# A change to a kernel

A Trainium2 kernel in raw Bass. Each change is traced through the code before it is run; then its result is given, and at the end why.

## The inputs

From the reference program:

~~~python
kernel_name = 'mk_decoder_postln_d2_seqx_r4_f9ab96'
~~~

The reference program's inputs, by name, type and shape:

~~~text
x: float32 [32, 256, 256]
ctx_1024: float32 [32, 256, 256]
mask_BxS2_bf1: bool [32, 256]
L0_attn_Wq: float32 [256, 1024]
L0_attn_bq: float32 [1024]
L0_attn_Wk: float32 [256, 1024]
L0_attn_bk: float32 [1024]
L0_attn_Wv: float32 [256, 1024]
L0_attn_bv: float32 [1024]
L0_attn_Wo: float32 [1024, 256]
L0_attn_bo: float32 [256]
L0_xattn_igate_w: float32 [8, 768]
L0_xattn_igate_b: float32 [8]
L0_xattn_fgate_w: float32 [8, 768]
L0_xattn_fgate_b: float32 [8]
L0_xattn_out_w: float32 [256]
L0_ffn_w_gate: float32 [1024, 256]
L0_ffn_w_up: float32 [1024, 256]
L0_ffn_w_down: float32 [256, 1024]
L1_attn_norm_w: float32 [256]
L1_attn_norm_b: float32 [256]
L1_attn_in_w: float32 [256, 1024]
L1_attn_in_b: float32 [1024]
L1_attn_conv_w: float32 [512, 4]
L1_attn_conv_b: float32 [512]
L1_attn_bc_w: float32 [512, 32]
L1_attn_bc_b: float32 [32]
L1_attn_dtr_w: float32 [512, 16]
L1_attn_dtr_b: float32 [16]
L1_attn_dt_w: float32 [16, 512]
L1_attn_dt_b: float32 [512]
L1_attn_out_w: float32 [512, 256]
L1_attn_out_b: float32 [256]
L1_xattn_Wq: float32 [256, 256]
L1_xattn_bq: float32 [256]
L1_xattn_Wkv: float32 [256, 512]
L1_xattn_bkv: float32 [512]
L1_xattn_Wp: float32 [256, 256]
L1_xattn_bp: float32 [256]
L1_ffn_weight: float32 [256, 256]
~~~

## The kernel

This version passes the check below. Parts that the changes do not touch are left out, as marked.

~~~python
from contextlib import ExitStack
import numpy as np
import concourse.bass as bass
from concourse import mybir
B, S, D = 32, 256, 256
P = 128
TB, KC = S // P, D // P
SLOTS = 2
TURNS = B // SLOTS
AH, AD = 16, 64
POOL = 4
INNER = AH * AD
IC = INNER // P
HC = AH * POOL
MH, MD = 8, 32
FI = 1024
FC = FI // P
CH, CB = 512, 4
NS = 16
TAPS = 4
XH, XD = 16, 16
QB = 4
EPS = 1e-5
MAGIC = 1.5 * 2.0 ** 23
NEG = -1e30
LNS = 7
K_DVE = 190
def constants():
    f = np.float32
    tok = np.arange(S).reshape(TB, P).T
    ident = np.eye(P, dtype=f)
    pool = np.zeros((P, TB, POOL), f)
    pool[:, :, 0] = tok == 0
    for c in range(1, POOL):
        pool[:, :, c] = ((tok > 64 * (c - 1)) & (tok <= 64 * c)) / 64.0
    seen = 64 * np.arange(POOL)[None, None, None, :] <= tok[:, :, None, None]
    amask = np.where(np.broadcast_to(seen, (P, TB, AH, POOL)), 0.0, NEG).astype(f)
    sel = np.zeros((32, 32, P), f)
    sel[np.arange(32), np.arange(32), :] = 1.0
    maxrow = np.zeros((XH, QB, P), f)
    for h in range(XH):
        maxrow[h, h // 4, 32 * (h % 4) + 16] = 1.0
    ones17 = np.zeros((1, P), f)
    ones17[0, 17::32] = 1.0
    krow = np.zeros((P, 1), f)
    krow[16::32] = 1.0
    qrow = np.zeros((P, 1), f)
    qrow[17::32] = 1.0
    return {"c_ident": ident, "c_pool": pool.reshape(P, -1), "c_amask": amask.reshape(P, -1),
            "c_sel": sel.reshape(32, -1), "c_maxrow": maxrow.reshape(XH, -1), "c_ones17": ones17,
            "c_krow": krow, "c_qrow": qrow}
def build(nc, a, out):
    f32, bf16 = mybir.dt.float32, mybir.dt.bfloat16
    ALU, ACT, AX = mybir.AluOpType, mybir.ActivationFunctionType, mybir.AxisListType
    MUL, ADD, SUB, MAX, MIN = ALU.mult, ALU.add, ALU.subtract, ALU.max, ALU.min
    V, T, G, A = nc.vector, nc.tensor, nc.gpsimd, nc.scalar
    keys_d = nc.dram_tensor("keys_d", (B, P, KC * HC), f32, kind="Internal").ap()
    kbias_d = nc.dram_tensor("kbias_d", (B, HC), f32, kind="Internal").ap()
    vals_d = nc.dram_tensor("vals_d", (B, AH, POOL, D), f32, kind="Internal").ap()
    ctx = ExitStack()
    with ctx:
        ctx.enter_context(nc.allow_non_contiguous_dma(reason="small vectors of the prologue"))
        def sb(name, shape, dt=f32):
            return ctx.enter_context(nc.sbuf_tensor(name, shape, dt))
        def sem(name):
            return ctx.enter_context(nc.semaphore(name))
        PS = ctx.enter_context(nc.psum_tensor("PS", [P, 8, 512], f32))
        ident = sb("ident", [P, P])
        identb = sb("identb", [P, P], bf16)
        amask = sb("amask", [P, TB * HC])
        sel = sb("sel", [32, 32, P])
# ... lines 72 to 75 left out
        chmean = sb("chmean", [P, NS])
# ... lines 77 to 94 left out
        cw = sb("cw", [P, CB, TAPS])
        cb = sb("cb", [P, CB])
        bcdW = sb("bcdW", [P, CB, 64])
        bcdb = sb("bcdb", [64, 1])
        dtW = sb("dtW", [64, CH])
        dtb = sb("dtb", [P, CB])
        moW = sb("moW", [P, CB, D])
        wq4 = sb("wq4", [P, KC, QB, P])
        wk4 = sb("wk4", [P, KC, QB, P])
        qb4 = sb("qb4", [P, QB])
        kb4 = sb("kb4", [P, QB])
        Wv = sb("Wv", [P, KC, D])
        Wp = sb("Wp", [P, KC, D])
# ... lines 108 to 136 left out
        with ExitStack() as early:
            def tmp(name, shape, dt=f32):
                return early.enter_context(nc.sbuf_tensor(name, shape, dt))
            XG = 4
            NX = B // XG
# ... lines 142 to 169 left out
            def _(g):
                for t in (bcdW, wq4, wk4, qb4, kb4, gw, bcdb):
                    G.memset(t[:], 0.0)
                for t in (onesm, onesrow, ones8):
                    G.memset(t[:], 1.0)
                G.memset(chmean[:], 1.0 / CH)
                G.memset(mhalf[:], -0.5).then_inc(tiles_set, 1)
                for k in range(NX):
                    if k >= 2:
                        g.wait_ge(pooled, k - 1)
                    g.dma_start(xall[:, k % 2], a_tok[:, XG * k:XG * (k + 1)]).then_inc(x_loaded[k % 2], 16)
            @block.sync
            def _(sp):
                sp.wait_ge(tiles_set, 1)
                def load(dst, src):
                    loads[0] += 1
                    sp.dma_start(dst, src).then_inc(w_loaded, 16)
                def row(name, lo=0, n=D):
                    return a[name][lo:lo + n].rearrange("(a n) -> a n", a=1).broadcast_to([P, n])
                def col(name):
                    return a[name].rearrange("(p a) -> p a", a=1)
# ... lines 191 to 196 left out
                for t, n in ((bqT, "L0_attn_bq"), (bkT, "L0_attn_bk"), (bvT, "L0_attn_bv"), (inb, "L1_attn_in_b"),
                             (cb, "L1_attn_conv_b"), (dtb, "L1_attn_dt_b")):
                    load(t[:], a[n].rearrange("(k p) -> p k", p=P))
                load(amask[:], a["c_amask"])
                load(sel[:], a["c_sel"].rearrange("p (n m) -> p n m", n=32))
                load(maxrow[:], a["c_maxrow"].rearrange("p (n m) -> p n m", n=QB))
                load(ones17[:], a["c_ones17"])
                load(krow[:], a["c_krow"])
                load(qrow[:], a["c_qrow"])
                for t, n in ((bo_b, "L0_attn_bo"), (ob_b, "L1_attn_out_b"), (bp_b, "L1_xattn_bp"),
                             (hw_b, "L0_xattn_out_w")):
                    load(t[:], row(n))
                load(bv_b[:], row("L1_xattn_bkv", D))
                load(gw[0:MH, :], a["L0_xattn_igate_w"])
                load(gw[32:32 + MH, :], a["L0_xattn_fgate_w"])
                load(igb[:], col("L0_xattn_igate_b"))
                load(fgb[32:32 + MH, :], col("L0_xattn_fgate_b"))
                load(nwb[:, 0, :], a["L1_attn_norm_w"].rearrange("(k p) -> p k", p=P))
# ... lines 215 to 246 left out
            def _(pe):
# ... lines 248 to 267 left out
                for m in range(4):
                    W = (Wk, Wva)[m // 2]
# ... lines 270 to 315 left out
                for n in range(3):
# ... lines 317 to 320 left out
                    for half in range(2):
                        if n:
                            pe.wait_ge(tern_kept, 2 * n - 1 + half)
                        at = 2048 * (1 + half)
                        for q in range(FC):
# ... lines 326 to 332 left out
            def _(act):
                act.wait_ge(w_loaded, 16 * loads[0])
                for q in range(4):
                    act.wait_ge(wq_turned, q + 1)
                    A.activation(WqT[:, 2 * q:2 * q + 2, :],
                                 PS[:, 1 + q, :].rearrange("p (u n) -> p u n", u=2), ACT.Copy).then_inc(wq_kept, 1)
                for m in range(4):
                    act.wait_ge(kv_made, m + 1)
# ... lines 341 to 362 left out
                for r in range(IC):
                    act.wait_ge(vals_made, r + 1)
                    at = 1 + 2 * (r % 2)
                    A.activation(valsT[:, 2 * r:2 * r + 2, :], PS[:, at:at + 2, 0:D], ACT.Copy).then_inc(vals_kept, 1)
                for n in range(3):
                    for half in range(2):
                        act.wait_ge(tern_turned, 2 * n + half + 1)
                        at = 2048 * (1 + half)
                        src = banks16[:, at:at + FI]
# ... lines 372 to 378 left out
            def _(dve):
                count = [0]
                def link(ins):
                    count[0] += 1
                    ins.then_inc(pro_dve, 1)
                    dve.wait_ge(pro_dve, count[0])
                dve.wait_ge(tiles_set, 1)
                dve.wait_ge(w_loaded, 16 * loads[0])
                dve.wait_ge(pooled, NX)
                V.tensor_copy(sumT[:], PS[:, 0, 0:KC * P].rearrange("p (k n) -> p k n", k=KC)).then_inc(sum_kept, 1)
                V.tensor_copy(identb[:], ident[:])
                link(V.tensor_scalar(sg1[:], sgr[:], 0.0, -1.0, ALU.is_lt, MUL))
                V.scalar_tensor_tensor(sg1[:], sgr[:], 0.0, sg1[:], ALU.is_gt, ADD).then_inc(sign_made, 1)
                V.tensor_tensor(kb4[:], kb4[:], krow[:].broadcast_to([P, QB]), ADD)
                V.tensor_tensor(qb4[:], qb4[:], qrow[:].broadcast_to([P, QB]), ADD)
                V.tensor_scalar(cw[:], cw[:], 0.5, None, MUL)
                V.tensor_scalar(cb[:], cb[:], 0.5, None, MUL)
                dve.wait_ge(gates_turned, 1)
# ... lines 397 to 403 left out
                for n in range(3):
                    dve.wait_ge(raw_loaded, 16 * (n + 1))
                    V.tensor_reduce(wsum[:, n:n + 1], wraw[:], axis=AX.X, op=ADD,
                                    apply_absolute_value=True).then_inc(mean_summed, 1)
                    dve.wait_ge(mean_summed_all, n + 1)
                    link(V.tensor_scalar(wsc[:, n:n + 1], PS[:, 7, 0:1], 1.0 / (FI * D), 1e-5, MUL, MAX))
# ... lines 410 to 415 left out
                    dve.wait_ge(tern_made, n + 1)
        def pair(name, shape, dt=f32):
            return [sb(f"{name}{s}", shape, dt) for s in range(SLOTS)]
        xin = pair("xin", [P, TB, D])
# ... lines 420 to 427 left out
        X = pair("X", [P, TB, D])
        XB = pair("XB", [P, TB, D])
        R = pair("R", [P, TB, D])
        stats = pair("stats", [P, TB, 6])
        mv = pair("mv", [P, TB, 2])
        rstd = pair("rstd", [P, TB])
        small = pair("small", [P, 8, TB])
        arena = [sb(f"arena{s}", [P, 12 * 1024]) for s in range(SLOTS)]
        def carve(s, at, *dims):
            n = int(np.prod(dims))
            flat = arena[s][:, at:at + n]
            if len(dims) == 1:
                return flat
            names = " ".join("abcd"[:len(dims)])
            return flat.rearrange(f"p ({names}) -> p {names}", **dict(zip("abcd", dims)))
        SC = [carve(s, 0, TB, AH, POOL) for s in range(SLOTS)]
        AM = [carve(s, 128, TB, AH) for s in range(SLOTS)]
        AT = [carve(s, 256, S) for s in range(SLOTS)]
        FX = [carve(s, 0, S) for s in range(SLOTS)]
        FA = [carve(s, 256, S) for s in range(SLOTS)]
        LF = [carve(s, 512, S) for s in range(SLOTS)]
        CS = [carve(s, 768, S) for s in range(SLOTS)]
        GM = [carve(s, 1024, 2, S) for s in range(SLOTS)]
        RM = [carve(s, 1536, S) for s in range(SLOTS)]
        GT = [carve(s, 1792, 2, TB, MH) for s in range(SLOTS)]
        EM = [carve(s, 1824, TB, MH) for s in range(SLOTS)]
        NR = [carve(s, 1840, TB, MH) for s in range(SLOTS)]
        HM = [carve(s, 1856, TB * MH) for s in range(SLOTS)]
        HV = [carve(s, 1872, TB * MH) for s in range(SLOTS)]
        VA = [carve(s, 1888, TB, MH, MD + 1) for s in range(SLOTS)]
        HH = [carve(s, 2416, TB, MH, MD) for s in range(SLOTS)]
        HQ = [carve(s, 2928, TB, MH, MD) for s in range(SLOTS)]
        DC = [carve(s, 3440, MH, 384) for s in range(SLOTS)]
        CC = [carve(s, 6512, MH, 384) for s in range(SLOTS)]
        QF = [carve(s, 0, TB, D) for s in range(SLOTS)]
        QB16 = [carve(s, 512, 256).bitcast(bf16).rearrange("p (t n) -> p t n", t=TB) for s in range(SLOTS)]
        QT16 = [carve(s, 768, 256).bitcast(bf16).rearrange("p (k n) -> p k n", k=KC) for s in range(SLOTS)]
        TH = [carve(s, 1024, FI) for s in range(SLOTS)]
# ... lines 466 to 468 left out
        PADDED = S + TAPS - 1
        XP = [carve(s, 0, CB, PADDED) for s in range(SLOTS)]
        XC = [carve(s, 1040, CB, S) for s in range(SLOTS)]
        XA = [carve(s, 2064, CB, S) for s in range(SLOTS)]
        ZG = [carve(s, 3088, CB, S) for s in range(SLOTS)]
        DT = [carve(s, 4112, CB, S) for s in range(SLOTS)]
        BCR = [carve(s, 5136, S) for s in range(SLOTS)]
        AB = [[carve(s, 5392 + 1024 * k, CB, S) for k in range(2)] for s in range(SLOTS)]
        BX = [carve(s, 7440, CB, S) for s in range(SLOTS)]
        HS = [carve(s, 8464, CB, S) for s in range(SLOTS)]
        YC = [[carve(s, 9488 + 1024 * k, CB, S) for k in range(2)] for s in range(SLOTS)]
        Q4 = [carve(s, 0, QB, S) for s in range(SLOTS)]
        K4 = [carve(s, 1024, QB, S) for s in range(SLOTS)]
        VX = [carve(s, 2048, TB, XH, XD + 1) for s in range(SLOTS)]
        MX = [carve(s, 2592, TB, XH) for s in range(SLOTS)]
        MT = [carve(s, 2624, S) for s in range(SLOTS)]
        PT = [[carve(s, 2880 + 512 * k, TB, S) for k in range(2)] for s in range(SLOTS)]
        OR = [carve(s, 3904, TB, XH) for s in range(SLOTS)]
        AO = [carve(s, 3936, TB, XH, XD) for s in range(SLOTS)]
        def bank(s, k, n=1):
            return PS[:, 4 * s + k, :] if n == 1 else PS[:, 4 * s + k:4 * s + k + n, :].rearrange("p b n -> p (b n)")
        def sems(*names):
            return [sem(n) for n in names]
        x_in = [sem(f"x_in{s}") for s in range(SLOTS)]
# ... lines 493 to 513 left out
        (x4_ready, x4_turned, x4_kept, q4_made, k4_made, q4_kept, k4_kept, v_made, vx_made, mneg_made, s_made,
         mx_made, mx_turned, mt_kept, mt_placed, q4_full, st_made, pt_made, xo_made, ao_made, ao_turned, ao_kept,
         xp_made, xp_res) = sems(
            "x4_ready", "x4_turned", "x4_kept", "q4_made", "k4_made", "q4_kept", "k4_kept", "v_made", "vx_made",
            "mneg_made", "s_made", "mx_made", "mx_turned", "mt_kept", "mt_placed", "q4_full", "st_made", "pt_made",
            "xo_made", "ao_made", "ao_turned", "ao_kept", "xproj_made", "xproj_res")
        x5_ready, x5_turned, x5_kept, y_made, y_ready = sems("x5_ready", "x5_turned", "x5_kept", "y_made", "y_ready")
        pads_set = sem("pads_set")
        passed = sem("passed")
        x3_ready = sem("x3_ready")
        dve_chain, act_chain, pool_chain = sem("dve_chain"), sem("act_chain"), sem("pool_chain")
        Y = pair("Y", [P, TB, D])
        PAIR = range(SLOTS)
        def once(eng, what, i, s):
            eng.wait_ge(what, i * SLOTS + (s + 1))
        def nth(eng, what, i, per_turn, n):
            eng.wait_ge(what, i * per_turn + n)
        def settled(eng):
            eng.sem_inc(passed, 1)
        block = ctx.enter_context(nc.Block())
        x_seq = a["x"].rearrange("b (t p) d -> b p t d", p=P)
        c_seq = a["ctx_1024"].rearrange("b (t p) d -> b p t d", p=P)
        y_seq = out.rearrange("b (t p) d -> b p t d", p=P)
        XLOADS, CLOADS = 4 * 16, 2 * 16
        @block.sync
        def _(sp):
            def load_x(s, b):
                sp.dma_start(xin[s][:], x_seq[b]).then_inc(x_in[s], 16)
                sp.dma_start(keys[s][:], keys_d[b].rearrange("p (k n) -> p k n", k=KC)).then_inc(x_in[s], 16)
                sp.dma_start(kbias[s][:], kbias_d[b].rearrange("(a n) -> a n", a=1)).then_inc(x_in[s], 16)
                sp.dma_start(vals[s][:], vals_d[b].rearrange("h c n -> (h c) n")).then_inc(x_in[s], 16)
            def load_c(s, b):
                sp.dma_start(cin[s][:], c_seq[b]).then_inc(c_in[s], 16)
                sp.dma_start(mrow[s][:], a["mask"][b].rearrange("(a n) -> a n", a=1)).then_inc(c_in[s], 16)
            def store(s, b, i):
                once(sp, y_ready, i, s)
                settled(sp)
                sp.dma_start(y_seq[b], Y[s][:]).then_inc(y_out[s], 16)
# ... lines 552 to 575 left out
        def _(g):
            with g.Fori(0, TURNS) as i:
                def pow_half(s, k):
                    nth(g, ln_var, i, LNS * SLOTS, SLOTS * k + s + 1)
                    G.tensor_tensor(rstd[s][:], rstd[s][:], mhalf[:, 0:TB], ALU.pow).then_inc(ln_rstd, 1)
                def add_bias(s, src, bias):
                    for tb in range(TB):
                        last = G.tensor_tensor(XB[s][:, tb, :], src[s][:, tb, :], bias[:], ADD)
                    last.then_inc(x_added, 1)
# ... lines 585 to 611 left out
                for s in PAIR:
                    G.memset(XP[s][:, :, 0:TAPS - 1], 0.0)
                    for k in range(2):
                        last = G.memset(AB[s][k][:, :, 0:1], 0.0)
                    last.then_inc(pads_set, 1)
                for s in PAIR:
                    once(g, x3_ready, i, s)
                    add_bias(s, X, ob_b)
                for s in PAIR:
                    pow_half(s, 3)
                for s in PAIR:
                    pow_half(s, 4)
                for s in PAIR:
                    once(g, x4_ready, i, s)
                    add_bias(s, X, bp_b)
                for s in PAIR:
                    pow_half(s, 5)
# ... lines 629 to 631 left out
        def _(act):
            K_ACT = 2 * SLOTS
            with act.Fori(0, TURNS) as i:
                count = [0]
                def link(ins):
                    count[0] += 1
                    ins.then_inc(act_chain, 1)
                    act.wait_ge(act_chain, i * K_ACT + count[0])
                def keep(dst, ps, made, kept, s, n=1):
                    once(act, made, i, s)
                    A.activation(dst, ps, ACT.Copy).then_inc(kept, 1)
                def turned(s, k=0):
                    return bank(s, k).rearrange("p (k n) -> p k n", k=KC)
# ... lines 645 to 648 left out
                for s in PAIR:
                    once(act, sc_less_max, i, s)
                    A.activation(SC[s], SC[s], ACT.Exp).then_inc(sc_exp, 1)
                for s in PAIR:
                    keep(AT[s][0:HC, :], bank(s, 2)[0:HC, 0:S], att_turned, att_kept, s)
# ... lines 654 to 660 left out
                for s in PAIR:
                    once(act, gm_turned, i, s)
                    ps = bank(s, 1)[:, 256:256 + 4 * MH].rearrange("p (g t h) -> p g t h", g=2, t=TB)
                    A.activation(GT[s], ps, ACT.Copy)
                    A.activation(EM[s], ps[:, 1], ACT.Exp, scale=-1.0).then_inc(em_made, 1)
                for s in PAIR:
                    once(act, em_made, i, s)
# ... lines 668 to 676 left out
                for s in PAIR:
                    once(act, q_turned, i, s)
                    A.activation(QT16[s], bank(s, 0).bitcast(bf16)[:, 0:KC * S].rearrange("p (k n) -> p k n", k=KC),
                                 ACT.Copy).then_inc(q_kept, 1)
                for tb in range(TB):
                    for s in PAIR:
                        nth(act, gu_made, i, TB * SLOTS, SLOTS * tb + s + 1)
                        A.activation(TH[s], bank(s, 0, 2), ACT.Tanh, scale=small[s][:, 2, tb:tb + 1]).then_inc(th_made, 1)
                for s in PAIR:
                    once(act, p2_scaled, i, s)
# ... lines 687 to 690 left out
                for tb in range(TB):
                    for s in PAIR:
                        nth(act, r_turned, i, TB * SLOTS, SLOTS * tb + s + 1)
                        A.activation(RT16[s][:, :, tb * P:(tb + 1) * P],
                                     bank(s, tb).bitcast(bf16).rearrange("p (q n) -> p q n", q=FC),
                                     ACT.Copy).then_inc(r_kept, 1)
                for s in PAIR:
                    once(act, n_turned, i, s)
# ... lines 699 to 709 left out
                for s in PAIR:
                    once(act, z_half, i, s)
                    A.activation(YC[s][0], ZG[s], ACT.Tanh).then_inc(z_tanh, 1)
                for s in PAIR:
                    once(act, xc_made, i, s)
                    A.activation(XA[s], XC[s], ACT.Tanh).then_inc(xc_tanh, 1)
                for s in PAIR:
                    once(act, bcd_made, i, s)
                    A.activation(BCR[s][0:48], bank(s, 2)[0:48, 0:S], ACT.Identity, bias=bcdb[0:48, :]).then_inc(bcd_kept, 1)
                A.preload_act_table_set("natural_log_exp_and_others")
                for s in PAIR:
                    once(act, dt_low, i, s)
                    A.activation(DT[s], DT[s], ACT.Exp).then_inc(dt_soft, 1)
                    nth(act, dt_soft, i, 2 * SLOTS, 2 * s + 1)
                    A.activation(DT[s], DT[s], ACT.Ln, bias=1.0).then_inc(dt_soft, 1)
                for s in PAIR:
                    once(act, dt_made, i, s)
                    for n in range(NS):
                        if n >= 2:
                            nth(act, yc_made, i, NS * SLOTS, NS * s + n - 1)
                        A.activation(AB[s][n % 2][:, :, 1:], DT[s][:, :, 1:], ACT.Exp,
                                     scale=-float(n + 1)).then_inc(ab_made, 1)
                for s in PAIR:
                    keep(xT[s][:], turned(s), x4_turned, x4_kept, s)
                for s in PAIR:
                    once(act, q4_made, i, s)
                    for q in range(QB):
                        last = A.activation(Q4[s][:, q, :], bank(s, 2, 2)[:, q * S:(q + 1) * S], ACT.Identity,
# ... lines 738 to 746 left out
                for s in PAIR:
                    for h in range(XH):
# ... lines 749 to 751 left out
                        A.activation(PT[s][h % 2], bank(s, h % 2).rearrange("p (t n) -> p t n", t=TB), ACT.Exp,
                                     scale=XD ** -0.5).then_inc(pt_made, 1)
                for s in PAIR:
                    keep(xT[s][:], turned(s), ao_turned, ao_kept, s)
# ... lines 756 to 759 left out
        def _(pe):
            with pe.Fori(0, TURNS) as i:
                def turn(s, src, made, k=0):
                    for kc in range(KC):
                        for tb in range(TB):
                            last = T.transpose(bank(s, k)[:, kc * S + tb * P:kc * S + (tb + 1) * P],
                                               src[:, tb, kc * P:(kc + 1) * P], ident[:])
                    last.then_inc(made, 1)
                def product(dst, lhs, rhs, n):
                    for k in range(n):
                        last = T.matmul(dst, lhs(k), rhs(k), start=(k == 0), stop=(k == n - 1))
                    return last
                def toks(tb):
                    return slice(tb * P, (tb + 1) * P)
                for s in PAIR:
# ... lines 775 to 826 left out
                for s in PAIR:
                    once(pe, em_made, i, s)
                    def scores(h):
                        rows, kc = slice(MD * (h % 4), MD * (h % 4) + MD), h // 4
                        if h >= 2:
                            nth(pe, cc_made, i, MH * SLOTS, MH * s + h - 1)
                        T.matmul(bank(s, h % 2)[:, 0:S], cT[s][rows, kc, 0:P], xT[s][rows, kc, :], start=True, stop=True)
                        T.matmul(bank(s, h % 2)[:, S:S + P], cT[s][rows, kc, P:S], xT[s][rows, kc, P:S],
                                 start=True, stop=True).then_inc(qk_made, 1)
                    scores(0)
                    scores(1)
# ... lines 838 to 896 left out
                for s in PAIR:
                    once(pe, bcd_kept, i, s)
                    once(pe, z_half, i, s)
                    for c in range(CB):
                        last = T.matmul(bank(s, 0, 2)[:, c * S:(c + 1) * S], dtW[32:48, c * P:(c + 1) * P],
                                        BCR[s][32:48], start=True, stop=True)
                    last.then_inc(dt_raw, 1)
                for s in PAIR:
                    once(pe, dt_made, i, s)
                    product(bank(s, 3)[0:NS, 0:S], lambda c: chmean[:], lambda c: DT[s][:, c, :], CB).then_inc(dtm_made, 1)
                for s in PAIR:
                    once(pe, u_made, i, s)
                    def cast(n):
                        dst = bank(s, 2 + n % 2)
                        T.matmul(dst[:, 0:S], sel[:, n, :], BCR[s][0:32], start=True, stop=True)
                        T.matmul(dst[:, S:], sel[:, NS + n, :], BCR[s][0:32], start=True, stop=True).then_inc(bc_cast, 1)
                    cast(0)
                    cast(1)
                    for n in range(NS):
                        nth(pe, yc_made, i, NS * SLOTS, NS * s + n + 1)
                        if n + 2 < NS:
                            cast(n + 2)
                        for half in range(2):
                            last = T.matmul(bank(s, half), ident[:],
                                            YC[s][n % 2][:, 2 * half:2 * half + 2, :].rearrange("p c n -> p (c n)"),
                                            start=(n == 0), stop=(n == NS - 1))
                        last.then_inc(y_summed, 1)
                for s in PAIR:
                    once(pe, g_made, i, s)
                    for tb in range(TB):
                        last = product(bank(s, 2)[:, tb * D:(tb + 1) * D], lambda c: XA[s][:, c, toks(tb)],
                                       lambda c: moW[:, c, :], CB)
                    last.then_inc(mo_made, 1)
                for s in PAIR:
# ... lines 931 to 977 left out
                    def shifted(h):
                        rows = slice(32 * (h % 4), 32 * (h % 4) + 32)
                        if h >= 2:
                            nth(pe, pt_made, i, XH * SLOTS, XH * s + h - 1)
                        for sb_ in range(TB):
                            last = T.matmul(bank(s, h % 2)[:, sb_ * S:(sb_ + 1) * S], K4[s][rows, h // 4, toks(sb_)],
                                            Q4[s][rows, h // 4, :], start=True, stop=True)
                        last.then_inc(st_made, 1)
# ... lines 986 to 1014 left out
        def _(dve):
            with dve.Fori(0, TURNS) as i:
                count = [0]
                def link(ins):
                    count[0] += 1
                    ins.then_inc(dve_chain, 1)
                    dve.wait_ge(dve_chain, i * K_DVE + count[0])
                def ln_stats(s, src):
                    for tb in range(TB):
                        last = V.bn_stats(stats[s][:, tb, :], src[:, tb, :])
                    link(last)
                    settled(dve)
                    for tb in range(TB):
                        last = V.bn_aggr(mv[s][:, tb, :], stats[s][:, tb, :])
                    link(last)
                    V.tensor_scalar(rstd[s][:], mv[s][:, :, 1], EPS, None, ADD).then_inc(ln_var, 1)
                def ln_apply(s, src, dst, k, ready=None):
                    nth(dve, ln_rstd, i, LNS * SLOTS, SLOTS * k + s + 1)
                    for tb in range(TB):
                        last = V.tensor_scalar(dst[:, tb, :], src[:, tb, :], mv[s][:, tb, 0:1], rstd[s][:, tb:tb + 1],
                                               SUB, MUL)
                    if ready is None:
                        link(last)
                    else:
                        last.then_inc(ready, 1)
                        once(dve, ready, i, s)
                def residual(s, ps, base, k):
                    link(V.tensor_tensor(R[s][:], ps.rearrange("p (t n) -> p t n", t=TB), base[s][:], ADD))
                    ln_stats(s, R[s])
# ... lines 1044 to 1114 left out
                for s in PAIR:
# ... lines 1116 to 1124 left out
                    link(last)
                    V.tensor_scalar(QB16[s], QF[s], -MAGIC, 127.0, ADD, MIN).then_inc(q_made, 1)
                for tb in range(TB):
                    for s in PAIR:
# ... lines 1129 to 1145 left out
                for tb in range(TB):
                    for s in PAIR:
                        once(dve, p2_shifted, i, s)
                        V.tensor_scalar(R16[s][:, tb, :], P2[s][:, tb, :], -MAGIC, 127.0, ADD, MIN).then_inc(r_made, 1)
                for s in PAIR:
                    once(dve, ff_out, i, s)
# ... lines 1152 to 1181 left out
                for s in PAIR:
                    once(dve, xc_tanh, i, s)
                    V.scalar_tensor_tensor(XA[s], XA[s], 1.0, XC[s], ADD, MUL).then_inc(xa_made, 1)
                for s in PAIR:
                    once(dve, z_tanh, i, s)
                    link(V.scalar_tensor_tensor(ZG[s], YC[s][0], 1.0, ZG[s], ADD, MUL))
                for s in PAIR:
                    once(dve, dt_raw, i, s)
                    for c in range(CB):
                        last = V.tensor_scalar(DT[s][:, c, :], bank(s, 0, 2)[:, c * S:(c + 1) * S], dtb[:, c:c + 1],
                                               0.0, ADD, MIN)
                    last.then_inc(dt_low, 1)
                for s in PAIR:
                    nth(dve, dt_soft, i, 2 * SLOTS, 2 * (s + 1))
                    V.tensor_scalar(DT[s], DT[s], 0.001, 0.1, MAX, MIN).then_inc(dt_made, 1)
                for s in PAIR:
                    once(dve, dtm_made, i, s)
                    V.tensor_tensor(BCR[s][0:NS], bank(s, 3)[0:NS, 0:S], BCR[s][0:NS], MUL).then_inc(u_made, 1)
                for s in PAIR:
                    once(dve, pads_set, i, s)
                    for n in range(NS):
                        ps = bank(s, 2 + n % 2)
                        nth(dve, bc_cast, i, NS * SLOTS, NS * s + n + 1)
                        link(V.tensor_tensor(BX[s], XA[s], ps[:, 0:S].unsqueeze(1).broadcast_to([P, CB, S]), MUL))
                        nth(dve, ab_made, i, NS * SLOTS, NS * s + n + 1)
                        link(V.tensor_tensor_scan(HS[s].rearrange("p c n -> p (c n)"),
                                                  AB[s][n % 2].rearrange("p c n -> p (c n)"),
                                                  BX[s].rearrange("p c n -> p (c n)"), 0.0, MUL, ADD))
                        if n >= 2:
                            nth(dve, y_summed, i, NS * SLOTS, NS * s + n - 1)
                        V.tensor_tensor(YC[s][n % 2], HS[s], ps[:, S:].unsqueeze(1).broadcast_to([P, CB, S]), MUL)\
                         .then_inc(yc_made, 1)
                for s in PAIR:
                    nth(dve, y_summed, i, NS * SLOTS, NS * (s + 1))
                    V.tensor_tensor(XA[s].rearrange("p c n -> p (c n)"), bank(s, 0, 2),
                                    ZG[s].rearrange("p c n -> p (c n)"), MUL).then_inc(g_made, 1)
                for s in PAIR:
                    once(dve, mo_made, i, s)
                    nth(dve, x_added, i, 3 * SLOTS, SLOTS + s + 1)
                    residual(s, bank(s, 2), XB, 4)
                for s in PAIR:
                    ln_apply(s, R[s], X[s], 4, x4_ready)
# ... lines 1224 to 1234 left out
                for s in PAIR:
                    for r in range(TB * QB):
                        tb, j = divmod(r, QB)
                        nth(dve, s_made, i, TB * QB * SLOTS, TB * QB * s + r + 1)
                        V.tensor_reduce(MX[s][:, tb].rearrange("p (q j) -> p j q", j=4)[:, j],
                                        bank(s, 2 * (r % 2), 2).rearrange("p (q n) -> p q n", q=QB), axis=AX.X, op=MAX,
                                        negate=True).then_inc(mx_made, 1)
                for s in PAIR:
                    once(dve, mt_placed, i, s)
# ... lines 1244 to 1266 left out
_INS = {"x": "x", "ctx_1024": "ctx_1024", "mask_BxS2_bf1": "mask"}
def kernel(**inputs):
# ... lines 1269 to 1272 left out
    for name, v in {**inputs, **constants()}.items():
# ... lines 1274 to 1277 left out
        args[_INS.get(name, name)] = nc.dram_tensor(f"in_{name}", v.shape, mybir.dt.from_np(v.dtype),
                                                    kind="ExternalInput").ap()
    out = nc.dram_tensor("out_dram", (B, S, D), mybir.dt.float32, kind="ExternalOutput").ap()
# ... lines 1281 to 1284 left out
~~~

## The check

Each version is built for the chip and then run in the instruction-level simulator with its race detector on. The run must end, and the outputs must be finite and agree with the reference within bounds. A version can fail by a data race, a semaphore race, a deadlock, NaN or inf, wrong values, a read of memory that it has not written, or a refusal by the build. The simulator fills memory that was never written with NaN and refuses most reads of bytes that still belong to an earlier tile. The race detector takes semaphore waits and drains, with what follows from them, as order. Queue order serves between TensorE's matmuls and transposes, except in the row-tile case below; on another engine it does not order a compute instruction's write after an earlier compute instruction's read, whatever the distance. It also counts as data races, when nothing orders them, two engines on one PSUM bank and 32-partition quadrant, reads included; two matmuls from different row tiles of one tiling mode into one bank and quadrant; and two Pool instructions in which different Q7 cores both read or both write the same 16 partitions, the cores being counted from each operand's start partition. A wait on an engine's compute instruction covers its earlier compute instructions. Most reads of SBUF or PSUM bytes last written under another tensor's name are refused, padding included.

## Change 1, to the kernel above

~~~diff
--- before.py
+++ after.py
@@ -18,13 +18,16 @@
 CH, CB = 512, 4
 NS = 16
 TAPS = 4
+DT_MIN, DT_MAX = 0.001, 0.1
+REPS = P // NS
 XH, XD = 16, 16
 QB = 4
 EPS = 1e-5
 MAGIC = 1.5 * 2.0 ** 23
 NEG = -1e30
 LNS = 7
-K_DVE = 190
+ARENA = 11536
+K_DVE = 193
 def constants():
     f = np.float32
     tok = np.arange(S).reshape(TB, P).T
@@ -42,13 +45,24 @@
         maxrow[h, h // 4, 32 * (h % 4) + 16] = 1.0
     ones17 = np.zeros((1, P), f)
     ones17[0, 17::32] = 1.0
+    decu, decc = np.zeros((2, 4, NS, S)), np.zeros((2, 4, NS, S))
+    rate = float(f(DT_MAX)) * (np.arange(NS) + 1.0)[:, None]
+    for blk in range(4):
+        inside, end = np.arange(64 * blk, 64 * blk + 64), 64 * blk + 63
+        after = np.arange(end + 1, S)
+        decu[0, blk][:, inside] = np.exp(rate * (inside - end + 31))
+        decc[0, blk][:, inside] = np.exp(-rate * (inside - end + 31))
+        decu[1, blk][:, inside] = np.exp(-rate * (end - inside))
+        decc[1, blk][:, after] = np.exp(-rate * (after - end))
+    decu *= float(f(DT_MAX))
     krow = np.zeros((P, 1), f)
     krow[16::32] = 1.0
     qrow = np.zeros((P, 1), f)
     qrow[17::32] = 1.0
     return {"c_ident": ident, "c_pool": pool.reshape(P, -1), "c_amask": amask.reshape(P, -1),
             "c_sel": sel.reshape(32, -1), "c_maxrow": maxrow.reshape(XH, -1), "c_ones17": ones17,
-            "c_krow": krow, "c_qrow": qrow}
+            "c_krow": krow, "c_qrow": qrow, "c_decu": decu.reshape(P, S).astype(f),
+            "c_decc": decc.reshape(P, S).astype(f)}
 def build(nc, a, out):
     f32, bf16 = mybir.dt.float32, mybir.dt.bfloat16
     ALU, ACT, AX = mybir.AluOpType, mybir.ActivationFunctionType, mybir.AxisListType
@@ -98,6 +112,10 @@
         bcdb = sb("bcdb", [64, 1])
         dtW = sb("dtW", [64, CH])
         dtb = sb("dtb", [P, CB])
+        decu = sb("decu", [P, S])
+        decc = sb("decc", [P, S])
+        repW = sb("repW", [P, 2, CB, P])
+        repb = sb("repb", [P, 2])
         moW = sb("moW", [P, CB, D])
         wq4 = sb("wq4", [P, KC, QB, P])
         wk4 = sb("wk4", [P, KC, QB, P])
@@ -202,6 +220,12 @@
                 load(maxrow[:], a["c_maxrow"].rearrange("p (n m) -> p n m", n=QB))
                 load(ones17[:], a["c_ones17"])
                 load(krow[:], a["c_krow"])
+                load(decu[:], a["c_decu"])
+                load(decc[:], a["c_decc"])
+                for k in range(REPS):
+                    for g2 in range(2):
+                        load(repb[NS * k:NS * (k + 1), g2:g2 + 1],
+                             a["L1_attn_bc_b"][NS * g2:NS * (g2 + 1)].rearrange("(p a) -> p a", a=1))
                 load(qrow[:], a["c_qrow"])
                 for t, n in ((bo_b, "L0_attn_bo"), (ob_b, "L1_attn_out_b"), (bp_b, "L1_xattn_bp"),
                              (hw_b, "L0_xattn_out_w")):
@@ -384,6 +408,10 @@
                     dve.wait_ge(pro_dve, count[0])
                 dve.wait_ge(tiles_set, 1)
                 dve.wait_ge(w_loaded, 16 * loads[0])
+                for g2 in range(2):
+                    for c in range(CB):
+                        V.tensor_copy(repW[:, g2, c, :].rearrange("p (r n) -> p r n", n=NS),
+                                      bcdW[:, c, NS * g2:NS * (g2 + 1)].unsqueeze(1).broadcast_to([P, REPS, NS]))
                 dve.wait_ge(pooled, NX)
                 V.tensor_copy(sumT[:], PS[:, 0, 0:KC * P].rearrange("p (k n) -> p k n", k=KC)).then_inc(sum_kept, 1)
                 V.tensor_copy(identb[:], ident[:])
@@ -432,7 +460,7 @@
         mv = pair("mv", [P, TB, 2])
         rstd = pair("rstd", [P, TB])
         small = pair("small", [P, 8, TB])
-        arena = [sb(f"arena{s}", [P, 12 * 1024]) for s in range(SLOTS)]
+        arena = [sb(f"arena{s}", [P, ARENA]) for s in range(SLOTS)]
         def carve(s, at, *dims):
             n = int(np.prod(dims))
             flat = arena[s][:, at:at + n]
@@ -477,6 +505,11 @@
         BX = [carve(s, 7440, CB, S) for s in range(SLOTS)]
         HS = [carve(s, 8464, CB, S) for s in range(SLOTS)]
         YC = [[carve(s, 9488 + 1024 * k, CB, S) for k in range(2)] for s in range(SLOTS)]
+        XTK = [carve(s, 7440, TB, CH) for s in range(SLOTS)]
+        UC = [carve(s, 8464, 2, S) for s in range(SLOTS)]
+        SS = [carve(s, 8976, 384) for s in range(SLOTS)]
+        DMIN = carve(0, 9488, 2)
+        DROW = carve(0, 9490, 2)
         Q4 = [carve(s, 0, QB, S) for s in range(SLOTS)]
         K4 = [carve(s, 1024, QB, S) for s in range(SLOTS)]
         VX = [carve(s, 2048, TB, XH, XD + 1) for s in range(SLOTS)]
@@ -520,6 +553,10 @@
         x5_ready, x5_turned, x5_kept, y_made, y_ready = sems("x5_ready", "x5_turned", "x5_kept", "y_made", "y_ready")
         pads_set = sem("pads_set")
         passed = sem("passed")
+        at_clip = sb("at_clip", [1, 1], mybir.dt.int32)
+        least_made, least_turned, flag_made = sems("least_made", "least_turned", "flag_made")
+        (rep_made, uc_made, ss_made, ss_kept, ss_masked, xa_turned, xa_kept, yf_made) = sems(
+            "rep_made", "uc_made", "ss_made", "ss_kept", "ss_masked", "xa_turned", "xa_kept", "yf_made")
         x3_ready = sem("x3_ready")
         dve_chain, act_chain, pool_chain = sem("dve_chain"), sem("act_chain"), sem("pool_chain")
         Y = pair("Y", [P, TB, D])
@@ -530,6 +567,13 @@
             eng.wait_ge(what, i * per_turn + n)
         def settled(eng):
             eng.sem_inc(passed, 1)
+        def branch(eng, i):
+            eng.wait_ge(flag_made, i + 1)
+            settled(eng)
+            return eng.value_load(at_clip[0:1, 0:1], min_val=0, max_val=1) > 0
+        def skipped(eng, *counts):
+            for what, n in counts:
+                eng.sem_inc(what, n)
         block = ctx.enter_context(nc.Block())
         x_seq = a["x"].rearrange("b (t p) d -> b p t d", p=P)
         c_seq = a["ctx_1024"].rearrange("b (t p) d -> b p t d", p=P)
@@ -619,6 +663,15 @@
                     add_bias(s, X, ob_b)
                 for s in PAIR:
                     pow_half(s, 3)
+                with g.If(branch(g, i)):
+                    for s in PAIR:
+                        once(g, ss_kept, i, s)
+                        settled(g)
+                        diag = SS[s].rearrange("p (b n) -> p b n", n=P)[:, 0:3:2, :]
+                        G.affine_select(out=diag, in_=diag, compare_op=ALU.is_ge, fill=0.0, base=0,
+                                        pattern=[[0, 2], [1, P]], channel_multiplier=-1).then_inc(ss_masked, 1)
+                with g.Else():
+                    skipped(g, (ss_masked, SLOTS))
                 for s in PAIR:
                     pow_half(s, 4)
                 for s in PAIR:
@@ -722,13 +775,23 @@
                     A.activation(DT[s], DT[s], ACT.Exp).then_inc(dt_soft, 1)
                     nth(act, dt_soft, i, 2 * SLOTS, 2 * s + 1)
                     A.activation(DT[s], DT[s], ACT.Ln, bias=1.0).then_inc(dt_soft, 1)
-                for s in PAIR:
-                    once(act, dt_made, i, s)
-                    for n in range(NS):
-                        if n >= 2:
-                            nth(act, yc_made, i, NS * SLOTS, NS * s + n - 1)
-                        A.activation(AB[s][n % 2][:, :, 1:], DT[s][:, :, 1:], ACT.Exp,
-                                     scale=-float(n + 1)).then_inc(ab_made, 1)
+                with act.If(branch(act, i)):
+                    for s in PAIR:
+                        once(act, xa_turned, i, s)
+                        A.activation(XTK[s].rearrange("p t n -> p (t n)"), bank(s, 0, 2), ACT.Copy).then_inc(xa_kept, 1)
+                    for s in PAIR:
+                        once(act, ss_made, i, s)
+                        A.activation(SS[s], bank(s, 3)[:, 0:384], ACT.Copy).then_inc(ss_kept, 1)
+                    skipped(act, (ab_made, NS * SLOTS))
+                with act.Else():
+                    for s in PAIR:
+                        once(act, dt_made, i, s)
+                        for n in range(NS):
+                            if n >= 2:
+                                nth(act, yc_made, i, NS * SLOTS, NS * s + n - 1)
+                            A.activation(AB[s][n % 2][:, :, 1:], DT[s][:, :, 1:], ACT.Exp,
+                                         scale=-float(n + 1)).then_inc(ab_made, 1)
+                    skipped(act, (xa_kept, SLOTS), (ss_kept, SLOTS))
                 for s in PAIR:
                     keep(xT[s][:], turned(s), x4_turned, x4_kept, s)
                 for s in PAIR:
@@ -901,26 +964,57 @@
                         last = T.matmul(bank(s, 0, 2)[:, c * S:(c + 1) * S], dtW[32:48, c * P:(c + 1) * P],
                                         BCR[s][32:48], start=True, stop=True)
                     last.then_inc(dt_raw, 1)
-                for s in PAIR:
-                    once(pe, dt_made, i, s)
-                    product(bank(s, 3)[0:NS, 0:S], lambda c: chmean[:], lambda c: DT[s][:, c, :], CB).then_inc(dtm_made, 1)
-                for s in PAIR:
-                    once(pe, u_made, i, s)
-                    def cast(n):
-                        dst = bank(s, 2 + n % 2)
-                        T.matmul(dst[:, 0:S], sel[:, n, :], BCR[s][0:32], start=True, stop=True)
-                        T.matmul(dst[:, S:], sel[:, NS + n, :], BCR[s][0:32], start=True, stop=True).then_inc(bc_cast, 1)
-                    cast(0)
-                    cast(1)
-                    for n in range(NS):
-                        nth(pe, yc_made, i, NS * SLOTS, NS * s + n + 1)
-                        if n + 2 < NS:
-                            cast(n + 2)
-                        for half in range(2):
-                            last = T.matmul(bank(s, half), ident[:],
-                                            YC[s][n % 2][:, 2 * half:2 * half + 2, :].rearrange("p c n -> p (c n)"),
-                                            start=(n == 0), stop=(n == NS - 1))
-                        last.then_inc(y_summed, 1)
+                once(pe, least_made, i, SLOTS - 1)
+                settled(pe)
+                T.transpose(bank(0, 0)[0:1, 0:P], DMIN[:, 0:1], ident[:]).then_inc(least_turned, 1)
+                with pe.If(branch(pe, i)):
+                    for s in PAIR:
+                        for sb_ in range(TB):
+                            for c in range(CB):
+                                last = T.transpose(bank(s, sb_)[:, c * P:(c + 1) * P], XA[s][:, c, toks(sb_)], ident[:])
+                        last.then_inc(xa_turned, 1)
+                    for s in PAIR:
+                        for g2 in range(2):
+                            last = product(bank(s, 2)[:, g2 * S:(g2 + 1) * S],
+                                           lambda c: repW[:, g2, c, :], lambda c: XA[s][:, c, :], CB)
+                        last.then_inc(rep_made, 1)
+                    for s in PAIR:
+                        once(pe, uc_made, i, s)
+                        T.matmul(bank(s, 3)[:, 0:S], UC[s][:, 0, 0:P], UC[s][:, 1, :], start=True, stop=True)
+                        T.matmul(bank(s, 3)[:, S:S + P], UC[s][:, 0, P:S], UC[s][:, 1, P:S],
+                                 start=True, stop=True).then_inc(ss_made, 1)
+                    for s in PAIR:
+                        once(pe, ss_masked, i, s)
+                        once(pe, xa_kept, i, s)
+                        for c in range(CB):
+                            dst = bank(s, 2, 2)[:, c * S:(c + 1) * S]
+                            T.matmul(dst, XTK[s][:, 0, c * P:(c + 1) * P], SS[s][:, 0:S], start=True, stop=False)
+                            last = T.matmul(dst[:, P:S], XTK[s][:, 1, c * P:(c + 1) * P], SS[s][:, S:S + P],
+                                            start=False, stop=True)
+                        last.then_inc(yf_made, 1)
+                    skipped(pe, (dtm_made, SLOTS), (bc_cast, NS * SLOTS), (y_summed, NS * SLOTS))
+                with pe.Else():
+                    for s in PAIR:
+                        once(pe, dt_made, i, s)
+                        product(bank(s, 3)[0:NS, 0:S], lambda c: chmean[:], lambda c: DT[s][:, c, :], CB).then_inc(dtm_made, 1)
+                    for s in PAIR:
+                        once(pe, u_made, i, s)
+                        def cast(n):
+                            dst = bank(s, 2 + n % 2)
+                            T.matmul(dst[:, 0:S], sel[:, n, :], BCR[s][0:32], start=True, stop=True)
+                            T.matmul(dst[:, S:], sel[:, NS + n, :], BCR[s][0:32], start=True, stop=True).then_inc(bc_cast, 1)
+                        cast(0)
+                        cast(1)
+                        for n in range(NS):
+                            nth(pe, yc_made, i, NS * SLOTS, NS * s + n + 1)
+                            if n + 2 < NS:
+                                cast(n + 2)
+                            for half in range(2):
+                                last = T.matmul(bank(s, half), ident[:],
+                                                YC[s][n % 2][:, 2 * half:2 * half + 2, :].rearrange("p c n -> p (c n)"),
+                                                start=(n == 0), stop=(n == NS - 1))
+                            last.then_inc(y_summed, 1)
+                    skipped(pe, (xa_turned, SLOTS), (rep_made, SLOTS), (ss_made, SLOTS), (yf_made, SLOTS))
                 for s in PAIR:
                     once(pe, g_made, i, s)
                     for tb in range(TB):
@@ -1193,28 +1287,50 @@
                     last.then_inc(dt_low, 1)
                 for s in PAIR:
                     nth(dve, dt_soft, i, 2 * SLOTS, 2 * (s + 1))
-                    V.tensor_scalar(DT[s], DT[s], 0.001, 0.1, MAX, MIN).then_inc(dt_made, 1)
-                for s in PAIR:
-                    once(dve, dtm_made, i, s)
-                    V.tensor_tensor(BCR[s][0:NS], bank(s, 3)[0:NS, 0:S], BCR[s][0:NS], MUL).then_inc(u_made, 1)
-                for s in PAIR:
-                    once(dve, pads_set, i, s)
-                    for n in range(NS):
-                        ps = bank(s, 2 + n % 2)
-                        nth(dve, bc_cast, i, NS * SLOTS, NS * s + n + 1)
-                        link(V.tensor_tensor(BX[s], XA[s], ps[:, 0:S].unsqueeze(1).broadcast_to([P, CB, S]), MUL))
-                        nth(dve, ab_made, i, NS * SLOTS, NS * s + n + 1)
-                        link(V.tensor_tensor_scan(HS[s].rearrange("p c n -> p (c n)"),
-                                                  AB[s][n % 2].rearrange("p c n -> p (c n)"),
-                                                  BX[s].rearrange("p c n -> p (c n)"), 0.0, MUL, ADD))
-                        if n >= 2:
-                            nth(dve, y_summed, i, NS * SLOTS, NS * s + n - 1)
-                        V.tensor_tensor(YC[s][n % 2], HS[s], ps[:, S:].unsqueeze(1).broadcast_to([P, CB, S]), MUL)\
-                         .then_inc(yc_made, 1)
-                for s in PAIR:
-                    nth(dve, y_summed, i, NS * SLOTS, NS * (s + 1))
-                    V.tensor_tensor(XA[s].rearrange("p c n -> p (c n)"), bank(s, 0, 2),
-                                    ZG[s].rearrange("p c n -> p (c n)"), MUL).then_inc(g_made, 1)
+                    V.tensor_scalar(DT[s], DT[s], DT_MIN, DT_MAX, MAX, MIN).then_inc(dt_made, 1)
+                    once(dve, dt_made, i, s)
+                    link(V.tensor_reduce(DMIN[:, s:s + 1], DT[s].rearrange("p c n -> p (c n)"), axis=AX.X, op=MIN))
+                    if s:
+                        V.tensor_tensor(DMIN[:, 0:1], DMIN[:, 0:1], DMIN[:, 1:2], MIN).then_inc(least_made, 2)
+                dve.wait_ge(least_turned, i + 1)
+                link(V.tensor_reduce(DROW[0:1, 0:1], bank(0, 0)[0:1, 0:P], axis=AX.X, op=MIN))
+                V.tensor_scalar(at_clip[:], DROW[0:1, 0:1], DT_MAX, None, ALU.is_ge).then_inc(flag_made, 1)
+                SCAN_LINKS = 2 * NS * SLOTS
+                with dve.If(branch(dve, i)):
+                    for s in PAIR:
+                        once(dve, rep_made, i, s)
+                        for g2, table in ((0, decu), (1, decc)):
+                            last = V.scalar_tensor_tensor(UC[s][:, g2, :], bank(s, 2)[:, g2 * S:(g2 + 1) * S],
+                                                          repb[:, g2:g2 + 1], table[:], ADD, MUL)
+                        last.then_inc(uc_made, 1)
+                    for s in PAIR:
+                        once(dve, yf_made, i, s)
+                        V.tensor_tensor(XA[s].rearrange("p c n -> p (c n)"), bank(s, 2, 2),
+                                        ZG[s].rearrange("p c n -> p (c n)"), MUL).then_inc(g_made, 1)
+                    skipped(dve, (u_made, SLOTS), (yc_made, NS * SLOTS), (dve_chain, SCAN_LINKS))
+                with dve.Else():
+                    for s in PAIR:
+                        once(dve, dtm_made, i, s)
+                        V.tensor_tensor(BCR[s][0:NS], bank(s, 3)[0:NS, 0:S], BCR[s][0:NS], MUL).then_inc(u_made, 1)
+                    for s in PAIR:
+                        once(dve, pads_set, i, s)
+                        for n in range(NS):
+                            ps = bank(s, 2 + n % 2)
+                            nth(dve, bc_cast, i, NS * SLOTS, NS * s + n + 1)
+                            link(V.tensor_tensor(BX[s], XA[s], ps[:, 0:S].unsqueeze(1).broadcast_to([P, CB, S]), MUL))
+                            nth(dve, ab_made, i, NS * SLOTS, NS * s + n + 1)
+                            link(V.tensor_tensor_scan(HS[s].rearrange("p c n -> p (c n)"),
+                                                      AB[s][n % 2].rearrange("p c n -> p (c n)"),
+                                                      BX[s].rearrange("p c n -> p (c n)"), 0.0, MUL, ADD))
+                            if n >= 2:
+                                nth(dve, y_summed, i, NS * SLOTS, NS * s + n - 1)
+                            V.tensor_tensor(YC[s][n % 2], HS[s], ps[:, S:].unsqueeze(1).broadcast_to([P, CB, S]), MUL)\
+                             .then_inc(yc_made, 1)
+                    for s in PAIR:
+                        nth(dve, y_summed, i, NS * SLOTS, NS * (s + 1))
+                        V.tensor_tensor(XA[s].rearrange("p c n -> p (c n)"), bank(s, 0, 2),
+                                        ZG[s].rearrange("p c n -> p (c n)"), MUL).then_inc(g_made, 1)
+                    skipped(dve, (uc_made, SLOTS))
                 for s in PAIR:
                     once(dve, mo_made, i, s)
                     nth(dve, x_added, i, 3 * SLOTS, SLOTS + s + 1)
~~~

### Trace

1. The diff in order.
- Constants: `K_DVE` 190→193, `ARENA` 11536, `DT_MIN`/`DT_MAX`, `REPS`=8, new tables `c_decu` and `c_decc` [128,256].
- New SBUF: `decu`, `decc`, `repW`, `repb`, `at_clip`. Two table loads plus 16 small loads on `w_loaded`.
- Prologue DVE: 8 copies `bcdW`→`repW`.
- Arena carves: `XTK` 7440, `UC` 8464, `SS` 8976, `DMIN`/`DROW` 9488/9490 of arena 0.
- Eleven semaphores, and the helpers `branch` and `skipped`.
- Pool, ACT, PE and DVE: If/Else, with matrix products in Then and the old scan in Else. Banks 0-3 per slot.

2. Space. `arena` loses 752·4·2 = 6016 B. Additions are 1024+1024+4096+8+4 = 6156 B, so the growth is about 140 B before padding. The total cannot be formed. `YC` ends at 9488+2048 = 11536, exactly `ARENA`; `CC` ends at 9584. Printed carves fit.

3. Are the new operands written first? `repW` is copied after `w_loaded` reaches `16 * loads[0]`, which counts the new loads. `repb` gets 8·16 = 128 partitions in both columns. `repW` column r·16+n holds weight n, matching `decu` row half·64+blk·16+n. Some `bcdW` loads are left out; `sel` uses rows n and 16+n, which agrees with g2 = 0 and 1.

4. `dve_chain`. New links are two reduces into `DMIN` and one into `DROW`, which is 3, so 193. Else has 2·16·2 = 64 links; Then adds `SCAN_LINKS` = 64 with no link inside. At i=0, i=1 and i=15 later links wait on i·193+count, and the path taken does not matter. All links are waited on before the bulk increment, so it closes.

5. Other counts per turn. Then: PE gives `dtm_made` 2, `bc_cast` 32, `y_summed` 32; DVE `u_made` 2, `yc_made` 32; ACT `ab_made` 32. These equal the Else increments. Else: PE gives `xa_turned`, `rep_made`, `ss_made`, `yf_made` 2 each; ACT `xa_kept`, `ss_kept`; Pool `ss_masked`; DVE `uc_made`. `g_made` rises by 2 in both. `least_made` rises by 2 once, and PE waits 2i+2. Counts balance.

6. Can the Then path stall? PE transposes and makes `rep`; DVE makes `uc`; PE makes `ss`; ACT copies; Pool masks; PE makes `yf`; DVE makes `g`. ACT first waits for `xa_turned`, which PE emits without waiting on ACT. Pool reaches the branch after `pow_half(s, 3)`, whose `ln_var` precedes the branch. No cycle.

7. The flag. Is `at_clip` overwritten before every engine has loaded it? Each engine's load lies before later instructions on which DVE waits: Pool's `ln_rstd`, PE's `mo_made`, ACT's later results. The next write is a turn later. DVE itself waits for `flag_made` before loading. Clipping to 0.1 and comparing with `is_ge` 0.1 use the same fp32 value. Closed.

8. `DMIN` lies in `YC[0][0]`. ACT's tanh there was read by the linked `ZG` operation before `DMIN` is written. PE's read ends before `least_turned`. `DROW` is read before `flag_made`, on which DVE waits, so Else may overwrite it. Bank(0,0) is read by DVE before the flag, and PE's transposes come after it.

9. PSUM in Then. Banks 0/1 hold 4·128 columns each, copied to `XTK`. Bank 2 holds `rep`, after `bcd_kept`. Bank 3 columns 0:384 hold scores. `yf` writes banks 2 and 3 only after `ss_masked`, which follows ACT's read of bank 3, while DVE's read of bank 2 precedes `uc_made`. In `yf` the second matmul has `start=False` on columns P:S, whose bits the first set; per the Trainium skill's PSUM page it adds. The start for c=1 clears bits of a finished group only. No conflict.

10. Arena hazards. `XTK` covers 7440:8464, `UC` 8464:8976, `SS` 8976:9360: disjoint, and away from `AB` (5392:7440), `XA` and `ZG`. Earlier `CC` readers on PE precede the PE signals. Leaving out the `pads_set` wait in Then exposes no reader of `AB`, and Pool's later `x_added` orders its memsets before reuse.

11. Algebra of the kept entries. Same block: exp(rate(s−end+31))·exp(−rate(t−end+31)) = exp(−rate(t−s)). Later blocks: exp(−rate(end−s))·exp(−rate(t−end)), the same. Times 0.1 this is the mean dt. The mask keeps t−p ≥ 0 in blocks 0 and 2 of `SS`, and block 1 needs no mask. Correct.

12. What do the masked entries hold before the mask? Row n=15 has rate 1.6. At s=end, `decu` is 0.1·exp(49.6) ≈ 3.5e20. At t=end−63, `decc` is exp(51.2) ≈ 1.7e22. Both fit fp32. The matmul multiplies them: 0.1·exp(100.8) ≈ 6e42, times B·C. The fp32 limit is 3.4e38, so overflow occurs when |B·C| exceeds about 6e-5. For n=14 the factor is 0.1·exp(94.5) ≈ 1.1e40, overflowing above about 0.03. The four in-block corners per sequence, over 32 sequences, all meet this.

13. Does the mask close it? `G.affine_select` runs after `T.matmul` has put the value in PSUM and `A.activation(SS[s], bank(s, 3)[:, 0:384], ACT.Copy)` has read it. The final output would be zero-filled and finite, but inf or NaN has passed on the way. The offset of 31 balances the factors and does not limit their product.

14. Is Then taken? min(x,0) followed by softplus is at least 0.1 when x ≥ −2.25, which moderate projections satisfy everywhere. Weight scales are not printed; B and C of order 0.1 overflow plainly, while very small ones would not.

15. Weighing. Synchronization, counts and banks close. The exposed place is the score matmul in bank 3, whose masked in-block corners reach exp(100.8). With ordinary magnitudes, inf or NaN appears there and is read by ACT before Pool masks it. The remaining doubt is the scale of B·C and whether inf that is later masked is tolerated. Forecast: non-finite values on the way.

Verdict before the run: it produces NaN or inf (chance of passing: 42 in 100).

### Result

The version produced NaN or inf.

~~~text
NonfiniteError: PS has 201 nonfinite elements, 0.408935546875%
~~~

## Trying a fix

Step 12 found it: 201 nonfinite elements are 0.408935546875% of 128·384, exactly ACT's read of `bank(s, 3)[:, 0:384]`. Recentring cannot shrink exp(100.8). Source chunks of 32 must cap it at exp(49.6), each row serving its chunk and everything later, filling the same eight `REPS` rows.

~~~diff
--- before.py
+++ after.py
@@ -46,13 +46,12 @@
     ones17 = np.zeros((1, P), f)
     ones17[0, 17::32] = 1.0
-    decu, decc = np.zeros((2, 4, NS, S)), np.zeros((2, 4, NS, S))
+    decu, decc = np.zeros((REPS, NS, S)), np.zeros((REPS, NS, S))
+    span = S // REPS
     rate = float(f(DT_MAX)) * (np.arange(NS) + 1.0)[:, None]
-    for blk in range(4):
-        inside, end = np.arange(64 * blk, 64 * blk + 64), 64 * blk + 63
-        after = np.arange(end + 1, S)
-        decu[0, blk][:, inside] = np.exp(rate * (inside - end + 31))
-        decc[0, blk][:, inside] = np.exp(-rate * (inside - end + 31))
-        decu[1, blk][:, inside] = np.exp(-rate * (end - inside))
-        decc[1, blk][:, after] = np.exp(-rate * (after - end))
+    for blk in range(REPS):
+        first, end = span * blk, span * (blk + 1) - 1
+        inside, reach = np.arange(first, end + 1), np.arange(first, S)
+        decu[blk][:, inside] = np.exp(-rate * (end - inside))
+        decc[blk][:, reach] = np.exp(-rate * (reach - end))
     decu *= float(f(DT_MAX))
     krow = np.zeros((P, 1), f)
~~~

For every source s and later t exactly one row per state contributes, giving 0.1·exp(−rate(t−s)). Masked products stay near 3.5e20 times B·C, and both factors remain normal where they matter; distant ones vanish harmlessly. Row order blk·16+n still matches `repW` and `repb`, and shapes, counts and space stay unchanged. The remaining risk is a fault in the Then path after the score copy, which the stopped run never reached. Chance of passing: 82 in 100.

The patched version passed the check.

The pass confirms that capping the products of the two factors removes the nonfinite scores and that the Then path after the score copy completes within bounds; the patched version was not run on a chip. The patch cures the overflow and adds no wait. It keeps the matrix path and its 128 rows, giving up only the separate in-block and later-block rows. The pass does not measure how far B·C stays from overflow.

## Why change 1 failed

In most reads by an engine, ACT's copy here among them, the check refuses a nonfinite value, so a mask applied after such a read does not help. The message bears this out: its percentage counts 128·384 elements, the size of ACT's read, while the two score matmuls write 256 and 128 columns. Before the change the scan used only `ACT.Exp` with `scale=-float(n + 1)` on positive `DT`, so every decay factor was at most 1.

Every overflowing entry has t<s inside a block, which `fill=0.0` is meant to replace, so a chip may return correct results; that was not run.

The trace in hindsight. Steps 12 and 13 decided it, and their thresholds recount correctly: about 6e-5 for n=15 and about 0.03 for n=14. Step 14 rested on a guess, since weight scales are not printed. The first result settles its doubts: Then was taken, because the only 384-column read of PSUM that the change adds lies there, and B·C was large enough. It also settles step 15's doubt: this check refuses inf or NaN that is masked later. The patched version keeps the same eight rows per state but spends them on 32-token source chunks.

To carry over. When a decay exp(−rate·(t−s)) is split into two factors for a matmul with a later triangular mask, bound the product over the masked pairs too, at the highest rate and the full block length, not just each factor.
